# A change to a kernel

A Trainium2 kernel in Tile. Each change is traced through the code before it is run; then its result is given, and at the end why.

## The kernel

This version passes the check below. Parts that the changes do not touch are left out, as marked.

~~~python
import itertools
import math
from contextlib import ExitStack
import numpy as np
import concourse.bass as bass
import concourse.tile as tile
from concourse import mybir
from concourse.masks import make_identity
from concourse._compat import with_exitstack
F32 = mybir.dt.float32
AF = mybir.ActivationFunctionType
ALU = mybir.AluOpType
AX = mybir.AxisListType
PSUM = bass.MemoryType.PSUM
P = 128
EPS = 1e-5
NUM_HEADS = 16
HEAD_DIM = 32
N_GROUP = 4
TOPK_GROUP = 2
TOP_K = 2
def rope_table(seq_len, dim):
    pos = np.arange(seq_len, dtype=np.float32)[:, None]
    div = np.exp(np.arange(0, dim, 2, dtype=np.float32) * np.float32(-math.log(10000.0) / dim))
    angle = (pos * div.astype(np.float32)).astype(np.float64)
    pe = np.zeros((seq_len, dim), dtype=np.float32)
    pe[:, 0::2] = np.sin(angle)
    pe[:, 1::2] = np.cos(angle)
    return np.ascontiguousarray(pe.T)
# ... lines 30 to 58 left out
):
    nc = tc.nc
    B, S, D = x.shape
    NE, _, INTER = w_up.shape
    HID = shared_up.shape[1]
    NT = S // P
    NK = D // P
    NI = INTER // P
    NH = HID // P
    NGRP = NUM_HEADS // 4
    SCALE = 1.0 / math.sqrt(HEAD_DIM)
    GSZ = NE // N_GROUP
    HALF = S // 2
    T = B * S
    I32, U32 = mybir.dt.int32, mybir.dt.uint32
    const = ctx.enter_context(tc.tile_pool(name="const", bufs=1))
    small = ctx.enter_context(tc.tile_pool(name="small", bufs=4))
    sh = ctx.enter_context(tc.tile_pool(name="sh", bufs=1))
    ps_o = ctx.enter_context(tc.tile_pool(name="ps_o", bufs=8, space=PSUM))
    dram = ctx.enter_context(tc.tile_pool(name="dram", bufs=1, space=bass.MemoryType.DRAM))
    sb = ctx.enter_context(tc.tile_pool(name="sb", bufs=1))
    until_routed = ExitStack()
    at = until_routed.enter_context(tc.tile_pool(name="at", bufs=1))
    REGION = T + P
    NTILES = (TOP_K * T) // P + NE - 1
    W, NUMBER = D + 2 * NE, D + NE
    table = dram.tile([NE * REGION + P, W], F32, name="table")
    sums = [dram.tile([T + P, D], F32, name=f"sums_{i}") for i in range(2)]
    def load_rows(src, b, name):
        t = sh.tile([P, NT, D], F32, tag="x", name=f"{name}_{b}")
        for i in range(NT):
            nc.sync.dma_start(t[:, i, :], src[b, i * P : (i + 1) * P, :])
        return t
    xs, res = {0: load_rows(x, 0, "x")}, {}
    BLK = HEAD_DIM
    NB = P // BLK
    NV = 2
    NP = 4 - NV
    none = at.tile([P, NB, NV, NT, BLK], F32, tag="pB", name="none")
    none = none.rearrange("p j h c q -> p (j h c q)")[:, 0:W]
    nc.vector.memset(none, 0.0)
    nc.gpsimd.iota(none[:, NUMBER : NUMBER + 1], pattern=[[0, 1]], base=T, channel_multiplier=1,
                   allow_small_or_imprecise_dtypes=True)
    nc.sync.dma_start(table[NE * REGION :, :], none)
    none = table[NE * REGION :, :]
    ao = at.tile([P, NT, W], F32, name="ao")
    nc.gpsimd.memset(ao[:, :, NUMBER + 1 :], 0.0)
    numbers = sb.tile([P, B * NT], F32, name="numbers")
    nc.gpsimd.iota(numbers, pattern=[[P, B * NT]], base=0, channel_multiplier=1,
                   allow_small_or_imprecise_dtypes=True)
    experts_ = sb.tile([P, NE], F32, name="experts")
    nc.gpsimd.iota(experts_, pattern=[[1, NE]], base=0, channel_multiplier=0,
                   allow_small_or_imprecise_dtypes=True)
    ident = const.tile([P, P], F32, name="ident")
    make_identity(nc, ident)
    eps_t = const.tile([P, 1], F32, name="eps_t")
    nc.vector.memset(eps_t, EPS)
    nc.scalar.preload_act_table_set("natural_log_exp_and_others")
    def chunked(src, name, pool):
        t = pool.tile([P, src.shape[0] // P, src.shape[1]], F32, name=name)
        nc.sync.dma_start(t, src.rearrange("(c p) n -> p c n", p=P))
        return t
    def column(src, name):
        t = at.tile([P, 1], F32, name=name)
        nc.sync.dma_start(t, src.rearrange("(p o) -> p o", o=1))
        return t
    def on_all_partitions(src, name):
        n = src.shape[0]
        t = at.tile([P, n], F32, name=name)
        nc.sync.dma_start(t, src.partition_broadcast(P))
        return t
    def content_weights(w, b, name):
        wt = at.tile([P, D], F32, name=f"w_{name}")
        nc.sync.dma_start(wt, w)
        bt = at.tile([P, NGRP], F32, name=f"b_{name}")
        with nc.allow_non_contiguous_dma(reason="a bias of 2 KB, once"):
            nc.sync.dma_start(bt, b.rearrange("(m p) -> p m", p=P))
        return wt, bt
    def rope_weights(w, b, name):
        wt = at.tile([P, NK, HEAD_DIM], F32, name=f"w_{name}")
        nc.sync.dma_start(wt, w.rearrange("(c p) d -> p c d", p=P))
        bt = at.tile([P, 1], F32, name=f"b_{name}")
        for s in range(4):
            nc.sync.dma_start(
                bt[s * HEAD_DIM : (s + 1) * HEAD_DIM, :], b.rearrange("(p o) -> p o", o=1)
            )
        return wt, bt
    wdkv, bdkv = chunked(w_dkv, "wdkv", at), column(b_dkv, "bdkv")
    wdq, bdq = chunked(w_dq, "wdq", at), column(b_dq, "bdq")
    wkr, bkr = rope_weights(w_kr, b_kr, "kr")
    wqr, bqr = rope_weights(w_qr, b_qr, "qr")
    pe = at.tile([P, S], F32, name="pe")
    for s in range(4):
        nc.sync.dma_start(pe[s * HEAD_DIM : (s + 1) * HEAD_DIM, :], pe_t)
    wuk, buk = content_weights(w_uk, b_uk, "uk")
    wuq, buq = content_weights(w_uq, b_uq, "uq")
    for t in (wuq, buq, wqr, bqr):
        nc.vector.tensor_scalar(t, t, SCALE, None, ALU.mult)
    wuv = at.tile([P, D], F32, name="wuv")
    nc.sync.dma_start(wuv, w_uv)
    buv = at.tile([P, NK], F32, name="buv")
    with nc.allow_non_contiguous_dma(reason="a bias of 2 KB, once"):
        nc.sync.dma_start(buv, b_uv.rearrange("(m p) -> p m", p=P))
    wo = chunked(w_o, "wo", at)
    bo = on_all_partitions(b_o, "bo")
    wr = chunked(w_router_t, "wr", at)
    ebias = on_all_partitions(e_bias, "ebias")
    tri = const.tile([P, NE, NE], F32, name="tri")
    nc.vector.memset(tri, 0.0)
    for i in range(1, NE):
        nc.vector.memset(tri[:, i, 0:i], 1.0)
    wsd = const.tile([P, NH, D], F32, name="wsd")
    wsu = const.tile([P, NK, HID], F32, name="wsu")
    slots = [const.tile([P, NT, TOP_K], I32, name=f"slots_{b}") for b in range(B)]
    counts = [const.tile([P, NE], F32, name=f"counts_{i}") for i in range(B + 1)]
    ones = const.tile([P, P], F32, name="ones")
    nc.vector.memset(ones, 1.0)
    nc.vector.memset(counts[0], 0.0)
    earlier = const.tile([P, P], F32, name="earlier")
    nc.gpsimd.memset(earlier, 1.0)
    nc.gpsimd.affine_select(
        out=earlier, in_=earlier, pattern=[[1, P]], compare_op=ALU.is_gt, fill=0.0,
        base=0, channel_multiplier=-1,
    )
    eR = const.tile([P, NE], F32, name="eR")
    nc.gpsimd.iota(eR, pattern=[[REGION, NE]], base=P, channel_multiplier=0,
                   allow_small_or_imprecise_dtypes=True)
    def norm_stats(rows, name):
        n = len(rows)
        mv = small.tile([P, n, 2], F32, tag="mv", name=f"mv_{name}")
        for i, r in enumerate(rows):
            st = small.tile([P, 6], F32, tag="st", name=f"st_{name}_{i}")
            nc.vector.bn_stats(st, r)
            nc.vector.bn_aggr(mv[:, i, :], st)
        rstd = small.tile([P, n], F32, tag="rstd", name=f"rstd_{name}")
        nc.scalar.activation(rstd, mv[:, :, 1], AF.Ln, bias=eps_t)
        nc.scalar.activation(rstd, rstd, AF.Exp, scale=-0.5)
        t = small.tile([P, n], F32, tag="newton", name=f"newton_{name}")
        nc.vector.tensor_tensor(t, rstd, rstd, ALU.mult)
        nc.vector.scalar_tensor_tensor(t, mv[:, :, 1], EPS, t, ALU.add, ALU.mult)
        nc.vector.tensor_scalar(t, t, -0.5, 1.5, ALU.mult, ALU.add)
        nc.vector.tensor_tensor(rstd, rstd, t, ALU.mult)
        off = small.tile(list(rstd.shape), F32, tag="off", name=f"off_{name}")
        nc.vector.scalar_tensor_tensor(off, mv[:, :, 0], -1.0, rstd, ALU.mult, ALU.mult)
        return rstd, off
    def normalize(dst, src, rstd, off, i):
        nc.scalar.activation(
            dst, src, AF.Identity, bias=off[:, i : i + 1], scale=rstd[:, i : i + 1]
        )
    def turn_rows(rows, dstT, i, name):
        pt = ps_o.tile([P, NK, P], F32, tag="o", name=f"pt_{name}_{i}")
        for k in range(NK):
            nc.tensor.transpose(pt[:, k, :], rows[:, i, k * P : (k + 1) * P], ident)
        nc.scalar.copy(dstT[:, :, i * P : (i + 1) * P], pt)
    xnT, lat, vs, kq = {}, {}, {}, {}
    def norm_x(b):
        rstd, off = norm_stats([xs[b][:, i, :] for i in range(NT)], f"a{b}")
        for i in range(NT):
            normalize(xs[b][:, i, :], xs[b][:, i, :], rstd, off, i)
    def turn_x(b, i):
        if i == 0:
            xnT[b] = sh.tile([P, NK, S], F32, tag="xnT", name=f"xnT_{b}")
        turn_rows(xs[b], xnT[b], i, f"a{b}")
        if i == NT - 1:
            del xs[b]
    def project(b, what):
        w, bias = {"ckv": (wdkv, bdkv), "cq": (wdq, bdq)}[what]
        ps = ps_o.tile([P, S], F32, tag="o", name=f"ps_{what}_{b}")
        for k in range(NK):
            nc.tensor.matmul(
                ps, lhsT=w[:, k, :], rhs=xnT[b][:, k, :], start=(k == 0), stop=(k == NK - 1)
            )
        t = at.tile([P, S], F32, tag=what, name=f"{what}_{b}")
        nc.scalar.activation(t, ps, AF.Identity, bias=bias)
        lat[b, what] = t
    def project_rope(b):
        ps = ps_o.tile([P, S], F32, tag="o", name=f"ps_rope_{b}")
        for k in range(NK):
            for s, w in enumerate((wkr, wkr, wqr, wqr)):
                nc.tensor.matmul(
                    ps[s * HEAD_DIM : (s + 1) * HEAD_DIM, :],
                    lhsT=w[:, k, :],
                    rhs=xnT[b][:, k, :],
                    start=(k == 0),
                    stop=(k == NK - 1),
                )
        half = P // 2
        for i, (what, bias) in enumerate((("kr", bkr), ("qr", bqr))):
            r = slice(i * half, (i + 1) * half)
            t = at.tile([P, S], F32, tag=what, name=f"{what}_{b}")[0:half, :]
            nc.vector.scalar_tensor_tensor(t, ps[r, :], bias[r, :], pe[r, :], ALU.add, ALU.mult)
            lat[b, what] = t
    def rope_scores(b, a):
        tiles = []
        for qt in (2 * a, 2 * a + 1):
            ps = ps_o.tile([P, S], F32, tag="o", name=f"ps_rope_{b}_{qt}")
            r0 = qt % 2 * HEAD_DIM
            nc.tensor.matmul(
                ps,
                lhsT=lat[b, "qr"][r0 : r0 + HEAD_DIM, qt * P : (qt + 1) * P],
                rhs=lat[b, "kr"][r0 : r0 + HEAD_DIM, :],
                start=True,
                stop=True,
            )
            tiles.append(ps)
        for qt, ps in zip((2 * a, 2 * a + 1), tiles):
            rope[b, qt] = at.tile([P, S], F32, tag="rope", name=f"rope_{b}_{qt}", bufs=NT)
            nc.scalar.copy(rope[b, qt], ps)
    def values(b, i):
        if i == 0:
            vs[b] = at.tile([P, NT, D], F32, tag="v", name=f"v_{b}")
        ps = ps_o.tile([P, D], F32, tag="o", name=f"ps_v_{b}_{i}")
        nc.tensor.matmul(
            ps, lhsT=lat[b, "ckv"][:, i * P : (i + 1) * P], rhs=wuv, start=True, stop=True
        )
        nc.scalar.copy(vs[b][:, i, :], ps)
    def heads(b, m):
        got = []
        for w, bias, c, tag in (
            (wuk, buk, lat[b, "ckv"], "k"),
            (wuq, buq, lat[b, "cq"], "q"),
        ):
            ps = ps_o.tile([P, S], F32, tag="o", name=f"ps_{tag}_{b}_{m}")
            nc.tensor.matmul(ps, lhsT=w[:, m * P : (m + 1) * P], rhs=c, start=True, stop=True)
            t = at.tile([P, S], F32, tag=tag, name=f"{tag}_{b}_{m}", bufs=2)
            nc.scalar.activation(t, ps, AF.Identity, bias=bias[:, m : m + 1])
            got.append(t)
        kq[b, m] = got
    NSTEP = NGRP * NT
    rope, probs, pTs, ctxs, dens, wides = {}, {}, {}, {}, {}, {}
    last_max, last_turn = {}, []
    turned = [
        dram.tile([P, NB, NV * NT * BLK], F32, name=f"turned_{i}") for i in range(NT)
    ]
    def scores(b, g):
        m, qt = divmod(g, NT)
        k, q = kq[b, m]
        tiles, order = {}, [*range(NP, 4), *range(NP)]
        for h in order:
            tiles[h] = ps_o.tile([P, S], F32, tag="o", name=f"s_{b}_{g}_{h}")
            r0 = h * HEAD_DIM
            nc.tensor.matmul(
                tiles[h],
                lhsT=q[r0 : r0 + HEAD_DIM, qt * P : (qt + 1) * P],
                rhs=k[r0 : r0 + HEAD_DIM, :],
                start=True,
                stop=True,
            )
        pb = at.tile([P, NV, S], F32, tag="pb", name=f"pb_{b}_{g}")
        pr = [pb[:, h, :] for h in range(NV)]
        if NP:
            p = at.tile([P, NP, S], F32, tag="p", name=f"p_{b}_{g}", bufs=2)
            pr = [p[:, h, :] for h in range(NP)] + pr
        nmax = small.tile([P, 4], F32, tag="nmax", name=f"nmax_{b}_{g}")
        if qt == 0:
            dens[b, m] = small.tile([P, NT, 4], F32, tag="den", name=f"den_{b}_{m}")
        for h in order:
            p_h = pr[h]
            last_max[b, g] = nc.vector.tensor_tensor_reduce(
                out=p_h,
                in0=tiles[h],
                in1=rope[b, qt],
                scale=-1.0,
                scalar=3.0e38,
# ... lines 323 to 328 left out
            nc.scalar.activation(
                p_h,
                p_h,
                AF.Exp,
                bias=nmax[:, h : h + 1],
                scale=-1.0,
                accum_out=dens[b, m][:, qt, h : h + 1],
            )
        probs[b, g] = pr, pb
    def in_order(ins, behind, reason):
        tc.add_manual_dep(
            ins.ins,
            behind.ins.name,
            mybir.DependencyInfo(mybir.DependencyClass.NoSync, mybir.DependencyReason.SCHED_ONLY),
            reason=reason,
        )
    def by_vector(b, m):
        return (b, m) != (B - 1, NGRP - 1)
    def turned_probs(b, m):
        if (b, m) not in pTs:
            pT = NP and at.tile([P, NP, NT, S], F32, tag="pT", name=f"pT_{b}_{m}")
            pTb = at.tile([P, NT * NB, NV, NT, BLK], F32, tag="pTb", name=f"pTb_{b}_{m}")
            pTs[b, m] = pT, pTb
        return pTs[b, m]
    def keys_first(b, g, hs):
        m, qt = divmod(g, NT)
        for h in hs:
            pr = probs[b, g][0][h]
            pt = ps_o.tile([P, NT, P], F32, tag="o", name=f"pt_{b}_{g}_{h}")
            for c in range(NT):
                nc.tensor.transpose(pt[:, c, :], pr[:, c * P : (c + 1) * P], ident)
            pT, pTb = turned_probs(b, m)
            if h < NP:
                to = pT[:, h, :, qt * P : (qt + 1) * P]
            else:
                to = pTb[:, qt * NB : (qt + 1) * NB, h - NP].rearrange("p i c q -> p c i q")
                pt = pt.rearrange("p c (i q) -> p c i q", q=BLK)
            if (NP - 1 - h) % 2 == 0:
                nc.scalar.copy(to, pt)
            else:
                nc.vector.tensor_copy(to, pt)
    def blocks(b, g):
        pb, last = probs[b, g][1], last_max.pop((b, g))
        pB = at.tile([P, NB, NV, NT, BLK], F32, tag="pB", name=f"pB_{b}_{g}")
        for h in range(0, NV, 2):
            hs = slice(h, min(h + 2, NV))
            turn = nc.vector.transpose(
                pB[:, :, hs].rearrange("p j h c q -> p (h c) j q"),
                pb[:, hs].rearrange("p h (c j q) -> p (h c) j q", j=NB, q=BLK),
            )
            in_order(turn, last, "the exponentials take a while")
        last_turn.append(turn)
        to = turned[g % NT].rearrange("(j k) i x -> i k j x", k=BLK)
        for i in range(NB):
            nc.sync.dma_start(
                to[i], pB[i * BLK : (i + 1) * BLK].rearrange("k j h c q -> k j (h c q)")
            )
    def put_together(b, g):
        m, qt = divmod(g, NT)
        to = turned_probs(b, m)[1][:, qt * NB : (qt + 1) * NB]
        return nc.sync.dma_start(to.rearrange("p i h c q -> p i (h c q)"), turned[qt])
    def denominators(b, m):
        rden = small.tile([P, NT, 4], F32, tag="rden", name=f"rden_{b}_{m}")
        nc.vector.reciprocal(rden, dens.pop((b, m)))
        wide = at.tile([P, NT, P], F32, tag="wide", name=f"wide_{b}_{m}")
        nc.gpsimd.tensor_copy(
            wide.rearrange("p t (h d) -> p t h d", h=4),
            rden.unsqueeze(3).to_broadcast([P, NT, 4, HEAD_DIM]),
        )
        wides[b, m] = wide
    def turn_denominators(b, m, pt=None):
        wide = wides.pop((b, m))
        if pt is None:
            pt = ps_o.tile([P, NT, P], F32, tag="o", name=f"pt_d_{b}_{m}")
        for i in range(NT):
            nc.tensor.transpose(pt[:, i, :], wide[:, i, :], ident)
        ctxs[b, m] = at.tile([P, S], F32, tag="ctx", name=f"ctx_{b}_{m}", bufs=NGRP)
        nc.scalar.copy(ctxs[b, m], pt.rearrange("p t q -> p (t q)"))
    def weighted_sum(b, m, ps=None):
        if ps is None:
            ps = ps_o.tile([P, S], F32, tag="o", name=f"o_{b}_{m}")
        pT, pTb = pTs.pop((b, m))
        for c in range(NT):
            for h in range(4):
                r0 = h * HEAD_DIM
                col = (4 * m + h) * HEAD_DIM
                to = ps[r0 : r0 + HEAD_DIM, :]
                nc.tensor.matmul(
                    to if h < NP else to.rearrange("p (n q) -> p n q", q=BLK),
                    lhsT=vs[b][:, c, col : col + HEAD_DIM],
                    rhs=pT[:, h, c, :] if h < NP else pTb[:, :, h - NP, c, :],
                    start=(c == 0),
                    stop=(c == NT - 1),
                )
        nc.vector.tensor_tensor(ctxs[b, m], ps, ctxs[b, m], ALU.mult)
    def bias_out():
        wide = at.tile([P, NK, P], F32, tag="wide", name="wide_b")
        ps = ps_o.tile([P, D], F32, tag="o", name="ps_bias")
        for k in range(NK):
            nc.gpsimd.tensor_copy(wide[:, k, :], buv[:, k : k + 1].to_broadcast([P, P]))
            nc.tensor.matmul(
                ps, lhsT=wide[:, k, :], rhs=wo[:, k, :], start=(k == 0), stop=(k == NK - 1)
            )
        nc.vector.tensor_tensor(bo, bo, ps, ALU.add)
    xT, sc_, chosen_ = {}, {}, {}
    def project_out(b, i):
        if i == 0:
            res[b] = load_rows(x, b, "res")
        ps = ps_o.tile([P, D], F32, tag="o", name=f"ps_ao_{b}_{i}")
        for c in range(NK):
            out_of_group(ps, b, c, i)
        nc.vector.tensor_tensor(ao[:, i, 0:D], ps, bo, ALU.add)
    def store_x(b, i, rows):
        stored[b, i] = nc.sync.dma_start(out[b, i * P : (i + 1) * P, :], rows)
    stored = {}
    def residual(b):
        rows = [ao[:, i, 0:D] for i in range(NT)]
        rstd, off = norm_stats(rows, f"o{b}")
        for i, r in enumerate(rows):
            normalize(r, r, rstd, off, i)
            xb = res[b][:, i, :]
            nc.vector.tensor_tensor(xb, xb, r, ALU.add)
            store_x(b, i, xb)
    def norm_f(b):
        rstd, off = norm_stats([res[b][:, i, :] for i in range(NT)], f"f{b}")
        for i in range(NT):
            normalize(ao[:, i, 0:D], res[b][:, i, :], rstd, off, i)
        del res[b]
    def turn_f(b, i):
        if i == 0:
            xT[b] = sh.tile([P, NK, S], F32, tag="xT", name=f"xT_{b}", bufs=2)
        turn_rows(ao, xT[b], i, f"f{b}")
    def last_sequence(prev, fill):
        b = B - 1
        xT[b] = sh.tile([P, NK, S], F32, tag="xnT", name=f"xT_{b}")
        pt_den = ps_o.tile([P, NT, P], F32, tag="o", name=f"pt_d_{b}_last")
        ps_ctx = ps_o.tile([P, S], F32, tag="o", name=f"o_{b}_last")
        acc = [None] * NT
        def most(i):
            acc[i] = ps_o.tile([P, D], F32, tag="o", name=f"ps_acc_{i}")
            nc.tensor.matmul(acc[i], lhsT=ones[0:1, :], rhs=bo[0:1, :], start=True, stop=False)
            for c in range(NK - 1):
                out_of_group(acc[i], b, c, i)
        denominators(b, NGRP - 1)
        for i in range(2):
            most(i)
        keys_first(*prev, range(4))
        turn_denominators(b, NGRP - 1, pt_den)
        weighted_sum(b, NGRP - 1, ps_ctx)
        for i in range(NT):
            if i > 1:
                most(i)
            out_of_group(acc[i], b, NK - 1, i)
        for i in range(NT):
            ps, row, xb = acc[i], ao[:, i, 0:D], res[b][:, i, :]
# ... lines 484 to 488 left out
        for i in range(NT):
            turn_rows(ao, xT[b], i, f"f{b}")
            if i > 0:
                logits(b, i - 1)
            if i < NT - 1:
                fill(1.7)
        logits(b, NT - 1)
        sigmoid(b)
        groups(b)
# ... lines 498 to 503 left out
    def out_of_group(ps, b, c, i):
        nc.tensor.matmul(
            ps,
            lhsT=ctxs[b, c][:, i * P : (i + 1) * P],
            rhs=wo[:, c, :],
            start=(c == 0 and b < B - 1),
            stop=(c == NK - 1),
        )
    def top(values, n, k, per, name):
# ... lines 513 to 515 left out
        gt = sb.tile(shape, F32, tag=f"gt{n}", name=f"gt_{name}")
        nc.vector.tensor_tensor(gt, other, this, ALU.is_gt)
        eq = sb.tile(shape, F32, tag=f"eq{n}", name=f"eq_{name}")
        nc.vector.tensor_tensor(eq, other, this, ALU.is_equal)
        before = tri[:, 0:n, 0:n].unsqueeze(1).to_broadcast(shape)
        nc.vector.tensor_tensor(eq, eq, before, ALU.mult)
        nc.vector.tensor_tensor(gt, gt, eq, ALU.add)
        chosen = sb.tile([P, per, n], F32, tag=f"chosen{n}", name=f"chosen_{name}", bufs=2)
        nc.vector.tensor_reduce(chosen, gt, AX.X, ALU.add)
        nc.vector.tensor_scalar(chosen, chosen, float(k), None, ALU.is_lt)
        return chosen
    def logits(b, i):
        if i == 0:
            ps = ps_o.tile([P, S], F32, tag="o", name=f"ps_r_{b}")
            sc_[b] = ps[:, 0 : NT * NE].rearrange("p (t e) -> p t e", e=NE)
        for k in range(NK):
            nc.tensor.matmul(
                sc_[b][:, i, :],
                lhsT=xT[b][:, k, i * P : (i + 1) * P],
                rhs=wr[:, k, :],
                start=(k == 0),
                stop=(k == NK - 1),
            )
    def sigmoid(b):
        sc = sb.tile([P, NT, NE], F32, tag="sc", name=f"sc_{b}")
        nc.scalar.activation(sc, sc_[b], AF.Exp, scale=-1.0)
        nc.vector.tensor_scalar(sc, sc, 1.0, None, ALU.add)
        nc.vector.reciprocal(sc, sc)
        sc_[b] = sc
    def groups(b):
        sc = sc_[b]
        s = sb.tile([P, NT, NE], F32, tag="sm", name=f"s_{b}")
        nc.vector.tensor_tensor(s, sc, ebias.unsqueeze(1).to_broadcast([P, NT, NE]), ALU.add)
        assert GSZ == 4
        sg = s.rearrange("p t (g e) -> p (t g) e", e=GSZ)
        two = sb.tile([P, NT * N_GROUP, 6], F32, tag="two", name=f"two_{b}")
# ... lines 552 to 554 left out
        gs = sb.tile([P, NT, N_GROUP], F32, tag="gs", name=f"gs_{b}")
        nc.vector.tensor_reduce(gs.rearrange("p t g -> p (t g)"), two, AX.X, ALU.max)
        gm = top(gs, N_GROUP, TOPK_GROUP, NT, f"g_{b}")
        gmb = gm.rearrange("p t g -> p (t g)").unsqueeze(2).to_broadcast([P, NT * N_GROUP, GSZ])
        nc.vector.tensor_tensor(sg, sg, gmb, ALU.mult)
        nc.vector.tensor_scalar(sg, sg, 0.0, None, ALU.add)
        chosen_[b] = (s, sb.tile([P, NT, NE], F32, tag="chosen", name=f"chosen_{b}"))
    def experts(b):
        s, chosen = chosen_[b]
        best = sb.tile([P, NT, 8], F32, tag="best", name=f"best_{b}")
        where = sb.tile([P, NT, 8], U32, tag="where", name=f"where_{b}")
# ... lines 566 to 568 left out
        nth = sb.tile([P, NT, TOP_K], F32, tag="nth", name=f"nth_{b}")
        nc.vector.tensor_copy(nth, where[:, :, 0:TOP_K])
        shape = [P, NT, NE]
        second = sb.tile(shape, F32, tag="mine", name=f"second_{b}")
        for j, t in enumerate((chosen, second)):
            nc.vector.tensor_tensor(
                t, experts_.unsqueeze(1).to_broadcast(shape),
# ... lines 576 to 578 left out
    def weights(b):
        chosen = chosen_[b][1]
        comb = ao[:, :, D:NUMBER]
        nc.vector.tensor_tensor(comb, chosen, sc_[b], ALU.mult)
        total = sb.tile([P, NT], F32, tag="total", name=f"total_{b}")
        nc.vector.tensor_reduce(total, comb, AX.X, ALU.add)
        nc.vector.tensor_scalar(total, total, 1e-20, None, ALU.add)
        nc.vector.reciprocal(total, total)
        last = nc.vector.tensor_tensor(
            comb, comb, total.unsqueeze(2).to_broadcast([P, NT, NE]), ALU.mult
        )
        number = nc.vector.tensor_copy(
# ... lines 591 to 593 left out
    def assign(b):
        chosen = chosen_[b][1]
        cum = sb.tile([P, NT + 1, NE], F32, tag="cum", name=f"cum_{b}")
# ... lines 597 to 599 left out
        ps = ps_o.tile([P, S], F32, tag="o", name=f"ps_pos_{b}")
        pos = ps[:, 0 : (NT + 1) * NE].rearrange("p (t e) -> p t e", e=NE)
        nc.tensor.matmul(pos, lhsT=ones, rhs=cum, start=True, stop=False)
        nc.tensor.matmul(pos[:, 0:NT, :], lhsT=earlier, rhs=chosen, start=False, stop=True)
        nc.vector.tensor_tensor(counts[b + 1], pos[:, NT, :], counts[b], ALU.add)
        base = sb.tile([P, NE], F32, tag="base", name=f"base_{b}")
        nc.vector.tensor_tensor(base, counts[b], eR, ALU.add)
        slot = sb.tile([P, NT, NE], F32, tag="slot", name=f"slot_{b}")
# ... lines 608 to 610 left out
        mine = sb.tile([P, NT, NE], F32, tag="mine", name=f"mine_{b}")
        nc.vector.tensor_tensor(mine, slot, chosen, ALU.mult)
        pl = sb.tile([P, NT, TOP_K], F32, tag="place", name=f"place_{b}")
        total = sb.tile([P, NT], F32, tag="stotal", name=f"stotal_{b}")
# ... lines 615 to 618 left out
    def unordered(put):
        tc.declare_no_dep(put.ins, group="scatter", reason="the scatters write different rows")
        tc.add_to_no_dep_group("scatter", put.ins)
    def scatter(idx, src):
        unordered(
            nc.gpsimd.indirect_dma_start(
                out=table[:, :],
                out_offset=bass.IndirectOffsetOnAxis(ap=idx, axis=0),
                in_=src,
                in_offset=None,
            )
        )
    def load_shared():
        for w, src in ((wsu, shared_up), (wsd, shared_down)):
            yield nc.sync.dma_start(w, src.rearrange("(c p) n -> p c n", p=P))
    def clear():
        todo = [(1, c) for c in range(T // P + 1)] + [(0, T // P)]
        todo += [(0, c) for c in range((2 * B - LATE) * NT // 2, B * NT)]
        todo += [(None, e) for e in range(NE)]
        for i, c in todo:
            if i is None:
                yield nc.sync.dma_start(table[c * REGION : c * REGION + P, :], none)
            else:
                yield nc.sync.dma_start(sums[i][c * P : (c + 1) * P, :], none[:, 0:D])
    def send(b, i):
        for j in range(TOP_K):
            scatter(slots[b][:, i, j : j + 1], ao[:, i, :])
    hT, ysum = {}, {}
    def shared_up_chunk(b, a, i):
        if i == 0:
            hT[b] = sh.tile([P, NH, HALF], F32, tag="hT", name=f"hT_{b}_{a}")
        ps = ps_o.tile([P, S], F32, tag="o", name=f"h_{b}_{a}_{i}")
# ... lines 651 to 660 left out
    def shared_down_tile(b, a, t, half, finish):
        c = b * NT + 2 * a + t
        if half == 0:
            ysum[c] = ps_o.tile([P, D], F32, tag="o", name=f"y_{b}_{a}_{t}")
# ... lines 665 to 674 left out
    def store_shared(ps, c):
        y = sh.tile([P, D], F32, tag="ysh", name=f"ysh_{c}")
        nc.scalar.copy(y, ps)
        nc.sync.dma_start(sums[0][c * P : (c + 1) * P, :], y)
    UP, DOWN = 1.72, 3.43
    def shared_list(k, finish):
        b, a = divmod(k, 2)
        got = [(UP, lambda i=i: shared_up_chunk(b, a, i)) for i in range(NH)]
        got += [
            (DOWN, lambda t=t, i=i: shared_down_tile(b, a, t, i, finish))
            for t in range(NT // 2)
            for i in range(2)
        ]
        return got
    def plan():
        n = counts[B]
        t = sb.tile([P, NE], I32, tag="base", name="tiles_i")
        nc.vector.tensor_scalar(t, n, float(P - 1), None, ALU.add)
        nc.vector.tensor_scalar(t, t, P.bit_length() - 1, None, ALU.logical_shift_right)
        tiles = sb.tile([P, NE], F32, tag="sc", name="tiles")
        nc.vector.tensor_copy(tiles, t)
        ends = sb.tile([P, NE, NE], F32, tag="slot", name="ends")
# ... lines 697 to 699 left out
        first = sb.tile([P, NE], F32, tag="sm", name="first")
        nc.vector.tensor_reduce(first, ends, AX.X, ALU.add)
        last = sb.tile([P, NE], F32, tag="chosen", name="last")
        nc.vector.tensor_tensor(last, first, tiles, ALU.add)
        got = sb.tile([P, 3], F32, tag="stotal", name="got")
        cmp = sb.tile([P, NE], F32, tag="mine", name="cmp")
# ... lines 706 to 721 left out
        spread = at.tile([P, NT, P], F32, tag="wide", name="spread")[:, 0:3]
        for i in range(3):
            nc.vector.tensor_scalar(spread[:, i, :], ident, got[:, i : i + 1], None, ALU.mult)
        ps = ps_o.tile([P, S], F32, tag="o", name="ps_plan")[:, 0 : 3 * P]
# ... lines 726 to 728 left out
        expert = sb.tile([P, NTILES], F32, tag="expert", name="expert")
        nc.vector.tensor_copy(expert, ps[:, 0:NTILES])
        lists = sb.tile([P, 3, NTILES], I32, tag="lists", name="lists")
# ... lines 732 to 736 left out
        row = sb.tile([P, NTILES], F32, tag="row", name="row")
# ... lines 738 to 746 left out
    NBUF = 3
    def routed(rt, lists, expert):
        xg, xgT, hg, share, to = {}, {}, {}, {}, {}
        sets = []
        for i in range(NBUF):
            sets.append((
                rt.tile([P, NK, INTER], F32, name=f"set_up_{i}"),
                rt.tile([P, NI, D], F32, name=f"set_down_{i}"),
            ))
        def fetch_rows(j):
            row = nc.sync.value_load(lists[0:1, 0, j : j + 1], min_val=0, max_val=NE * REGION)
            xg[j] = rt.tile([P, W], F32, tag="xg", name=f"xg_{j}", bufs=4)
            nc.sync.dma_start(xg[j], table[bass.ds(row, P), :])
        def fetch_weights(j):
            e = nc.sync.value_load(lists[0:1, 1, j : j + 1], min_val=0, max_val=NE - 1)
            load = nc.sync.value_load(lists[0:1, 2, j : j + 1], min_val=0, max_val=1)
            wu, wd = sets[j % NBUF]
            nc.sync.dma_start(
                wu, w_up[bass.ds(e, 1)].rearrange("o (c p) i -> p (o c) i", p=P), cond=load
            )
            nc.sync.dma_start(
                wd, w_down[bass.ds(e, 1)].rearrange("o (c p) d -> p (o c) d", p=P), cond=load
            )
        def turn(j):
            pt = ps_o.tile([P, NK, P], F32, tag="o", name=f"pt_g_{j}")
            for k in range(NK):
                nc.tensor.transpose(pt[:, k, :], xg[j][:, k * P : (k + 1) * P], ident)
            xgT[j] = rt.tile([P, NK, P], F32, tag="xgT", name=f"xgT_{j}", bufs=4)
            nc.scalar.copy(xgT[j], pt)
            each = rt.tile([P, NE], F32, tag="each", name=f"each_{j}", bufs=2)
            share[j] = rt.tile([P, 1], F32, tag="share", name=f"share_{j}", bufs=4)
# ... lines 778 to 781 left out
            to[j] = rt.tile([P, 1], I32, tag="to", name=f"to_{j}", bufs=6)
            nc.vector.tensor_copy(to[j], xg[j][:, NUMBER : NUMBER + 1])
        def up(j):
            ph = ps_o.tile([P, S], F32, tag="o", name=f"hg_{j}")
# ... lines 786 to 794 left out
            h = rt.tile([P, NI * P], F32, tag="hgT", name=f"hgT_{j}", bufs=4)
# ... lines 796 to 798 left out
        def down(j):
            py = ps_o.tile([P, D], F32, tag="o", name=f"yg_{j}")
            for i in range(NI):
                nc.tensor.matmul(
                    py,
                    lhsT=hg[j][:, i * P : (i + 1) * P],
# ... lines 805 to 808 left out
            y = rt.tile([P, D], F32, tag="y", name=f"y_{j}", bufs=4)
            nc.vector.tensor_scalar(y, py, share[j], None, ALU.mult)
            nc.gpsimd.indirect_dma_start(
                out=sums[j % 2][:, :],
                out_offset=bass.IndirectOffsetOnAxis(ap=to[j], axis=0),
# ... lines 814 to 817 left out
        AHEAD = 3
# ... lines 819 to 834 left out
    SLOTS, LEAD = 10, 9
    def rows_of(t, c):
        return t[c * P : (c + 2) * P, :].rearrange("(t p) d -> p t d", p=P)
    def load_sums(c):
        acc_[c] = end.tile([P, 2, 2, D], F32, tag="end", name=f"end_{c}", bufs=SLOTS)
        for i in range(2):
            nc.sync.dma_start(acc_[c][:, i], rows_of(sums[i], c))
    def complete(c, tiles=(0, 1), shared=None):
        acc = acc_[c][:, 0]
        k = slice(tiles[0], tiles[-1] + 1)
        nc.vector.tensor_tensor(acc[:, k], acc[:, k], acc_[c][:, 1, k], ALU.add)
        if shared is not None:
            nc.vector.tensor_tensor(acc[:, tiles[0]], acc[:, tiles[0]], shared, ALU.add)
        rstd, off = norm_stats([acc[:, t] for t in tiles], f"y{c}_{tiles[0]}")
        for i, t in enumerate(tiles):
            normalize(acc[:, t], acc[:, t], rstd, off, i)
        b, i = divmod(c, NT)
        rows = out[b, (i + tiles[0]) * P : (i + tiles[-1] + 1) * P, :]
        add = nc.gpsimd.dma_start(
            rows.rearrange("(t p) d -> p t d", p=P), acc[:, k], accum_op=ALU.add
        )
        for t in tiles:
            tc.add_manual_dep(
# ... lines 858 to 862 left out
    LATE = 3
    BUDGET = 5.4
    MM = 0.858
    waiting = []
    def beside(b, g):
        now, e, n = [], b - 1, b + 1
        add = lambda cost, f, *args: now.append((cost, lambda: f(*args)))
        if e >= 0:
            if g in (2, 3):
                for i in (2 * g - 4, 2 * g - 3):
                    add(4 * MM, project_out, e, i)
            if g == 4:
                add(0, residual, e)
            if g == 5:
                add(0, norm_f, e)
            if g == 6:
                for i in range(NT):
                    add(0.44, turn_f, e, i)
            if g == 7:
                for i in range(NT):
                    add(0.9, logits, e, i)
                add(0, sigmoid, e)
                add(0, groups, e)
            if g == 8:
                add(0, experts, e)
            if g == 9:
                add(0, weights, e)
            if g == 10:
                add(0.5, assign, e)
            if g in (11, 12):
                for i in (2 * g - 22, 2 * g - 21):
                    add(0, send, e, i)
        if b < B:
            m, r = divmod(g, NT)
            if g == 0:
                add(MM, rope_scores, b, 1)
            if g == 1:
                for i in range(NT):
                    add(MM, values, b, i)
            if r == 2 and m + 1 < NGRP:
                add(2 * MM, heads, b, m + 1)
        if n < B:
            if g == 6:
                now.append((0, lambda: xs.__setitem__(n, load_rows(x, n, "x"))))
            if g == 8:
                add(0, norm_x, n)
            if g in (9, 10):
                for i in (2 * g - 18, 2 * g - 17):
                    add(0.44, turn_x, n, i)
            if g == 11:
                add(4 * MM, project, n, "cq")
            if g == 12:
                add(4 * MM, project, n, "ckv")
            if g == 13:
                add(4 * MM, project_rope, n)
            if g == 14:
                add(2 * MM, heads, n, 0)
            if g == 15:
                add(MM, rope_scores, n, 0)
        return now
    with tc.manual_schedule(engines={mybir.EngineType.PE}):
        norm_x(0)
        for i in range(NT):
            turn_x(0, i)
        for what in ("ckv", "cq"):
            project(0, what)
        project_rope(0)
        heads(0, 0)
        rope_scores(0, 0)
        def fill(room):
            while waiting and room > 0:
                cost, f, _ = waiting.pop(0)
                f()
                room -= cost
# ... lines 937 to 939 left out
        for b in range(B):
            for g in range(NSTEP):
                scores(b, g)
                now = beside(b, g)
                spent = sum(cost for cost, _ in now)
                at_hand = (b, g // NT - 1) if g >= NT else (b - 1, NGRP - 1)
                sum_up = g % NT == 1 and at_hand in pTs
                spent += 4 * MM * sum_up
                if g % NT == 0 and at_hand in dens:
                    denominators(*at_hand)
                    now.append((0.44, lambda h=at_hand: turn_denominators(*h)))
                room = min(max(room, -1.0), 1.7) + BUDGET - spent
                more = []
                while waiting and (room > 0 or g == 5 and waiting[0][2] < 2 * b - 4):
                    more.append(waiting.pop(0)[0:2])
                    room -= more[-1][0]
                if sum_up:
                    before, now, more = (more if g == 1 else now + more), (now if g == 1 else []), []
                    for cost, f in before:
                        f()
                    weighted_sum(*at_hand)
                if prev is not None:
                    keys_first(*prev, range(NP))
                    if by_vector(prev[0], prev[1] // NT):
                        moved = put_together(*prev)
                if by_vector(b, g // NT):
                    blocks(b, g)
                for cost, f in now + more:
                    f()
                if not by_vector(b, g // NT) and g < NSTEP - 1:
                    keys_first(b, g, range(NP, 4))
                prev = b, g
                if g == 7 and b > 0:
                    for k in (2 * b - 2, 2 * b - 1):
                        if k < 2 * B - LATE:
                            waiting += [(*w, k) for w in shared_list(k, store_shared)]
                if (b > 0 or g in (6, 9)) and moved is not None:
                    for ins in itertools.islice(spare, 1):
                        in_order(ins, moved, "others are waited for")
                if b == B - 1 and g == 11:
                    res[b] = load_rows(x, b, "res")
        while waiting[0][0] == UP:
# ... lines 982 to 987 left out
    for k in range(2 * B - LATE, 2 * B):
        def one(ps, c):
            complete(c - c % 2, (c % 2,), ps)
        for n, (cost, f) in enumerate(shared_list(k, one)):
            items.append((f, 2 * k if n == NH + 3 else None))
            if len(items) > 6 and n % 2 == 1:
                c = next(early, None)
                if c is not None:
                    items.append((lambda c=c: complete(c), c))
    assert next(early, None) is None
    order = [c for _, c in items if c is not None]
    acc_ = {}
    until_tail = ExitStack()
    rt = until_tail.enter_context(tc.tile_pool(name="rt", bufs=1))
# ... lines 1002 to 1004 left out
    end = ctx.enter_context(tc.tile_pool(name="end", bufs=1))
    with tc.manual_schedule(engines={mybir.EngineType.PE, mybir.EngineType.SP}):
        n = 0
        for f, c in [(None, None)] * LEAD + items:
            if f is not None:
                f()
            if (f is None or c is not None) and n < len(order):
                load_sums(order[n])
                n += 1
_INS = [
# ... lines 1015 to 1022 left out
def kernel(**inputs):
# ... lines 1024 to 1027 left out
    def give(name, a):
        arrays[name] = np.ascontiguousarray(a)
        args.append(
            nc.dram_tensor(name, a.shape, mybir.dt.from_np(a.dtype), kind="ExternalInput").ap()
        )
    for name in _INS:
        a = np.asarray(inputs[name])
        give(f"in_{name}_dram", a.T if name == "L0_ffn_router_weight" else a)
    shape = tuple(inputs["L0_attn_x"].shape)
    give("pe_dram", rope_table(shape[1], HEAD_DIM))
    args.append(nc.dram_tensor("out_0_dram", shape, F32, kind="ExternalOutput").ap())
    with tile.TileContext(nc) as tc:
        sandwich_kernel(tc, *args)
    r = run_bass_kernel_spmd(nc, [arrays], core_ids=[0])
    return r.results[0]["out_0_dram"]
~~~

## The check

Each version is built for the chip and then run in the instruction-level simulator with its race detector on. The run must end, and the outputs must be finite and agree with the reference within bounds. A version can fail by a data race, a semaphore race, a deadlock, NaN or inf, wrong values, a read of memory that it has not written, or a refusal by the build. The simulator fills memory that was never written with NaN and refuses most reads of bytes that still belong to an earlier tile. Tile gives a tile its slot at its first write; tiles of one tag take their slots in the order in which the code first writes them, while other ready work may be reordered; a deadlock over slots is found when the kernel is built.

## Change 1, to the kernel above

~~~diff
--- before.py
+++ after.py
@@ -134,25 +134,24 @@
         with nc.allow_non_contiguous_dma(reason="a bias of 2 KB, once"):
             nc.sync.dma_start(bt, b.rearrange("(m p) -> p m", p=P))
         return wt, bt
-    def rope_weights(w, b, name):
+    brope = at.tile([P, 1], F32, name="b_rope")
+    def rope_weights(w, b, s, name):
         wt = at.tile([P, NK, HEAD_DIM], F32, name=f"w_{name}")
         nc.sync.dma_start(wt, w.rearrange("(c p) d -> p c d", p=P))
-        bt = at.tile([P, 1], F32, name=f"b_{name}")
-        for s in range(4):
-            nc.sync.dma_start(
-                bt[s * HEAD_DIM : (s + 1) * HEAD_DIM, :], b.rearrange("(p o) -> p o", o=1)
-            )
-        return wt, bt
+        nc.sync.dma_start(
+            brope[s * HEAD_DIM : (s + 1) * HEAD_DIM, :], b.rearrange("(p o) -> p o", o=1)
+        )
+        return wt
     wdkv, bdkv = chunked(w_dkv, "wdkv", at), column(b_dkv, "bdkv")
     wdq, bdq = chunked(w_dq, "wdq", at), column(b_dq, "bdq")
-    wkr, bkr = rope_weights(w_kr, b_kr, "kr")
-    wqr, bqr = rope_weights(w_qr, b_qr, "qr")
-    pe = at.tile([P, S], F32, name="pe")
-    for s in range(4):
+    wkr = rope_weights(w_kr, b_kr, 2, "kr")
+    wqr = rope_weights(w_qr, b_qr, 3, "qr")
+    pe = at.tile([P // 2, S], F32, name="pe")
+    for s in range(2):
         nc.sync.dma_start(pe[s * HEAD_DIM : (s + 1) * HEAD_DIM, :], pe_t)
     wuk, buk = content_weights(w_uk, b_uk, "uk")
     wuq, buq = content_weights(w_uq, b_uq, "uq")
-    for t in (wuq, buq, wqr, bqr):
+    for t in (wuq, buq, wqr, brope[3 * HEAD_DIM :, :]):
         nc.vector.tensor_scalar(t, t, SCALE, None, ALU.mult)
     wuv = at.tile([P, D], F32, name="wuv")
     nc.sync.dma_start(wuv, w_uv)
@@ -161,7 +160,14 @@
         nc.sync.dma_start(buv, b_uv.rearrange("(m p) -> p m", p=P))
     wo = chunked(w_o, "wo", at)
     bo = on_all_partitions(b_o, "bo")
-    wr = chunked(w_router_t, "wr", at)
+    wr = at.tile([P, NK, BLK], F32, name="wr")
+    nc.gpsimd.memset(wr, 0.0)
+    nc.sync.dma_start(wr[:, :, 0:NE], w_router_t.rearrange("(c p) n -> p c n", p=P))
+    parts = at.tile([P, NE], F32, name="parts")
+    for c in range(NK):
+        r = slice(c * BLK, c * BLK + NE)
+        nc.vector.tensor_copy(parts[c * BLK : (c + 1) * BLK, :],
+                              ident[c * BLK : (c + 1) * BLK, r])
     ebias = on_all_partitions(e_bias, "ebias")
     tri = const.tile([P, NE, NE], F32, name="tri")
     nc.vector.memset(tri, 0.0)
@@ -233,26 +239,32 @@
         lat[b, what] = t
     def project_rope(b):
         ps = ps_o.tile([P, S], F32, tag="o", name=f"ps_rope_{b}")
-        for k in range(NK):
-            for s, w in enumerate((wkr, wkr, wqr, wqr)):
+        for k in range(0, NK, 2):
+            for s in range(4):
+                c = k + s // 2
                 nc.tensor.matmul(
                     ps[s * HEAD_DIM : (s + 1) * HEAD_DIM, :],
-                    lhsT=w[:, k, :],
-                    rhs=xnT[b][:, k, :],
+                    lhsT=(wkr, wqr)[s % 2][:, c, :],
+                    rhs=xnT[b][:, c, :],
                     start=(k == 0),
-                    stop=(k == NK - 1),
+                    stop=(k + 2 >= NK),
                 )
         half = P // 2
-        for i, (what, bias) in enumerate((("kr", bkr), ("qr", bqr))):
-            r = slice(i * half, (i + 1) * half)
-            t = at.tile([P, S], F32, tag=what, name=f"{what}_{b}")[0:half, :]
-            nc.vector.scalar_tensor_tensor(t, ps[r, :], bias[r, :], pe[r, :], ALU.add, ALU.mult)
+        both = at.tile([P, S], F32, tag="wide", name=f"both_{b}")[0:half, :]
+        nc.scalar.activation(both, ps[half:, :], AF.Identity, bias=brope[half:, :])
+        nc.vector.tensor_tensor(both, ps[0:half, :], both, ALU.add)
+        for i, what in enumerate(("kr", "qr")):
+            r = slice(i * HEAD_DIM, (i + 1) * HEAD_DIM)
+            t = at.tile([P, S], F32, tag=what, name=f"{what}_{b}")
+            nc.vector.tensor_tensor(t[0:HEAD_DIM, :], both[r, :], pe[r, :], ALU.mult)
+            for s in range(1, 4 if b > 0 else 1):
+                nc.sync.dma_start(t[s * HEAD_DIM : (s + 1) * HEAD_DIM, :], t[0:HEAD_DIM, :])
             lat[b, what] = t
-    def rope_scores(b, a):
+    def rope_scores(b, qts):
         tiles = []
-        for qt in (2 * a, 2 * a + 1):
+        for qt in qts:
             ps = ps_o.tile([P, S], F32, tag="o", name=f"ps_rope_{b}_{qt}")
-            r0 = qt % 2 * HEAD_DIM
+            r0 = qt * HEAD_DIM if b > 0 else 0
             nc.tensor.matmul(
                 ps,
                 lhsT=lat[b, "qr"][r0 : r0 + HEAD_DIM, qt * P : (qt + 1) * P],
@@ -261,7 +273,7 @@
                 stop=True,
             )
             tiles.append(ps)
-        for qt, ps in zip((2 * a, 2 * a + 1), tiles):
+        for qt, ps in zip(qts, tiles):
             rope[b, qt] = at.tile([P, S], F32, tag="rope", name=f"rope_{b}_{qt}", bufs=NT)
             nc.scalar.copy(rope[b, qt], ps)
     def values(b, i):
@@ -343,7 +355,7 @@
             reason=reason,
         )
     def by_vector(b, m):
-        return (b, m) != (B - 1, NGRP - 1)
+        return b > 0 and (b, m) != (B - 1, NGRP - 1)
     def turned_probs(b, m):
         if (b, m) not in pTs:
             pT = NP and at.tile([P, NP, NT, S], F32, tag="pT", name=f"pT_{b}_{m}")
@@ -532,9 +544,27 @@
             nc.tensor.matmul(
                 sc_[b][:, i, :],
                 lhsT=xT[b][:, k, i * P : (i + 1) * P],
-                rhs=wr[:, k, :],
+                rhs=wr[:, k, 0:NE],
                 start=(k == 0),
                 stop=(k == NK - 1),
+            )
+    def partial_logits(b):
+        ps = ps_o.tile([P, S], F32, tag="o", name=f"ps_rp_{b}")
+        for k in range(NK):
+            nc.tensor.matmul(
+                ps[k * BLK : (k + 1) * BLK, :], lhsT=wr[:, k, :], rhs=xT[b][:, k, :],
+                start=True, stop=True,
+            )
+        t = at.tile([P, S], F32, tag="wide", name=f"rp_{b}")
+        nc.scalar.copy(t, ps)
+        sc_[b] = t
+    def sum_logits(b):
+        t = sc_[b]
+        ps = ps_o.tile([P, S], F32, tag="o", name=f"ps_r_{b}")
+        sc_[b] = ps[:, 0 : NT * NE].rearrange("p (t e) -> p t e", e=NE)
+        for i in range(NT):
+            nc.tensor.matmul(
+                sc_[b][:, i, :], lhsT=t[:, i * P : (i + 1) * P], rhs=parts, start=True, stop=True
             )
     def sigmoid(b):
         sc = sb.tile([P, NT, NE], F32, tag="sc", name=f"sc_{b}")
@@ -878,9 +908,9 @@
             if g == 6:
                 for i in range(NT):
                     add(0.44, turn_f, e, i)
+                add(MM, partial_logits, e)
             if g == 7:
-                for i in range(NT):
-                    add(0.9, logits, e, i)
+                add(0.9, sum_logits, e)
                 add(0, sigmoid, e)
                 add(0, groups, e)
             if g == 8:
@@ -894,8 +924,8 @@
                     add(0, send, e, i)
         if b < B:
             m, r = divmod(g, NT)
-            if g == 0:
-                add(MM, rope_scores, b, 1)
+            if g == 0 and b == 0:
+                add(2 * MM, rope_scores, b, (2, 3))
             if g == 1:
                 for i in range(NT):
                     add(MM, values, b, i)
@@ -914,11 +944,11 @@
             if g == 12:
                 add(4 * MM, project, n, "ckv")
             if g == 13:
-                add(4 * MM, project_rope, n)
+                add(2 * MM, project_rope, n)
             if g == 14:
                 add(2 * MM, heads, n, 0)
             if g == 15:
-                add(MM, rope_scores, n, 0)
+                add(MM, rope_scores, n, range(NT))
         return now
     with tc.manual_schedule(engines={mybir.EngineType.PE}):
         norm_x(0)
@@ -928,7 +958,7 @@
             project(0, what)
         project_rope(0)
         heads(0, 0)
-        rope_scores(0, 0)
+        rope_scores(0, (0, 1))
         def fill(room):
             while waiting and room > 0:
                 cost, f, _ = waiting.pop(0)
@@ -943,7 +973,8 @@
                 now = beside(b, g)
                 spent = sum(cost for cost, _ in now)
                 at_hand = (b, g // NT - 1) if g >= NT else (b - 1, NGRP - 1)
-                sum_up = g % NT == 1 and at_hand in pTs
+                late = by_vector(*at_hand)
+                sum_up = g % NT == late and at_hand in pTs
                 spent += 4 * MM * sum_up
                 if g % NT == 0 and at_hand in dens:
                     denominators(*at_hand)
@@ -953,7 +984,7 @@
                 while waiting and (room > 0 or g == 5 and waiting[0][2] < 2 * b - 4):
                     more.append(waiting.pop(0)[0:2])
                     room -= more[-1][0]
-                if sum_up:
+                if sum_up and late:
                     before, now, more = (more if g == 1 else now + more), (now if g == 1 else []), []
                     for cost, f in before:
                         f()
@@ -966,7 +997,9 @@
                     blocks(b, g)
                 for cost, f in now + more:
                     f()
-                if not by_vector(b, g // NT) and g < NSTEP - 1:
+                if sum_up and not late:
+                    weighted_sum(*at_hand)
+                if not by_vector(b, g // NT) and (b, g) != (B - 1, NSTEP - 1):
                     keys_first(b, g, range(NP, 4))
                 prev = b, g
                 if g == 7 and b > 0:
~~~

### Trace

1. The diff, in order.
   - One `brope` [P,1] replaces two bias tiles. `rope_weights` fills quadrant 2 or 3 of it. `pe` has 64 partitions. The SCALE loop takes `brope[96:]`.
   - `wr` becomes [P,NK,32], zeroed by gpsimd, with columns 0:NE loaded. `parts` [P,NE] is cut from `ident`.
   - `project_rope` splits K over quadrant pairs, uses `both` (tag "wide") and copies `kr`/`qr` by DMA for b>0.
   - `rope_scores` takes a list of `qts`, with r0 = qt*32 for b>0.
   - `by_vector` is False for b=0.
   - `partial_logits` (tag "wide") and `sum_logits` replace `logits` in `beside`.
   - `beside`: new costs and rope calls.
   - Main loop: `late`, an earlier `weighted_sum` for b=0, and a wider `keys_first` condition.

2. Sizes. NK = NGRP = 4 from D = 512. `assert GSZ == 4` with N_GROUP 4 gives NE = 16. `range(NT)` with row groups 32*qt, and the existing [P,NT,P] tiles beside [P,S] ones, fit S = 512, NT = 4.

3. Are all rows of `brope` that are read written? Readers are `brope[half:, :]` and `brope[96:, :]`. DMAs write 64..95 with b_kr and 96..127 with b_qr, and the multiply scales 96..127 in place, after its load in code order. Rows 0..63 are unwritten and nobody names them.

4. `project_rope` by hand. k=0: s=0 gives wkr chunk 0 to quadrant 0, s=1 wqr chunk 0 to quadrant 1, s=2 wkr chunk 1 to quadrant 2, s=3 wqr chunk 1 to quadrant 3. k=2: chunks 2,2,3,3, with stop since 4>=4. Do four `start=True` in one bank erase each other? The Trainium skill (PSUM) says the clear covers the bank only in the quadrants the matmul writes, so each start stays in its own quadrant.
   Lower rows hold even chunks, upper rows odd chunks. ACT puts the upper half plus bias into `both` 0..63: kr at 0..31, qr at 32..63, matching the lower half. The add then gives the full sums. `both[r]` and `pe[r]` start at the same partition, 0 or 32, so the skill's VectorE quadrant hazard does not arise. One input of the add is PSUM, also legal.

5. `rope_scores`. b=0: only rows 0..31 of kr and qr are written (`range(1, 1)` is empty) and r0 = 0 for every qt. b>0: DMAs fill rows 32, 64 and 96 from rows 0:32, source and destination disjoint, with the wait supplied by Tile. qt=3 reads rows 96..127 of both operands. Do different row groups meet in one bank? Each qt writes its own PSUM tile, so they do not.
   `rope` has 4 slots. At g=15 all four tiles of n are written, after `scores(b,15)` in the code, whose DVE reads rope[b,3]; the matmuls behind that read are already earlier on PE. Nothing circular. For b=0, qts (2,3) follow `scores(0,0)`, and qt=2 is first read at g=2.

6. Router sums. `wr` columns 16..31 are zero, so `ps` rows 32k+16..32k+31 are zero and not unwritten. `partial_logits` has one matmul per quadrant, M=32. The copy reads 128 written rows. `parts` rows 32c+j have a one at column j for j<16; for j≥16 the ident columns 32c..32c+15 give zeros. The product is the sum over four chunks: the same logits. The four `start=True` in `sum_logits` clear each other's bits, but each group is one matmul, so no later add depends on them. `sc_` goes from SBUF tile to PSUM view before `sigmoid`. `logits` in the last sequence reads `wr[:, k, 0:NE]`, still loaded.

7. Tag "wide", one slot: can a use wait on a later one? For b>0: denominators at g=0, read at g=0; g=4 likewise; `rp` written at g=6, read at g=7; denominators g=8 and g=12, each read in its own step; `both` at g=13, read at once by DVE. Next use is g=0. Each last reader precedes the next writer in code order. `both_0` is consumed before any denominators. `bias_out`'s call site is unprinted, but it contains its own reader.

8. `weighted_sum` for b=0. g=3 ends with `keys_first(0,3,{2,3})`. At g=4: denominators(0,0), late=False, sum_up as 4%4==0 and (0,0) is in `pTs`. `keys_first(0,3,{0,1})` runs, then `now` with `turn_denominators`, then `weighted_sum(0,0)`. ctx exists, and all four heads and four qt are complete. Only afterwards does `keys_first(0,4,{2,3})` open pTb for m=1, so the single slot is freed earlier on PE.
   Turn to b=1, g=0: the new condition lets g=15 of b=0 run its heads 2,3; heads 0,1 follow at (1,0), then weighted_sum(0,3). `values(1,i)` comes at g=1, after vs[0] was read. `put_together(1,0)` fills pTb from (1,1) onward, after the pop.
   b=1, g=5: late=True, weighted_sum before keys_first, the earlier path. Last sequence: late is True for m=2 at g=13, and `(B-1,15)` is still skipped for heads 2,3.

9. Does `pb` clash for b=0? `keys_first(0,g,{2,3})` reads it at the end of step g; `scores(0,g+1)` rewrites it after. h=2 goes to DVE and h=3 to ACT; both write distinct pTb slices.

10. `moved` stays unset in b=0. At g=6 the test is `moved is not None`; its initial value lies in left-out lines. With None, the two spare items of b=0 slip. At (1,0) prev is not by_vector, so consumption starts at (1,1): `wsu`, then `wsd` at (1,2), ahead of shared work queued after g=7. Demand is 2 + (4B+1) + 1 + 6 + 16 = 4B+26; supply is 16(B-1)-1. For B=4 that is 42 against 47; larger B has more room. B is not printed, and a drain may be unprinted. `last_turn` is also longer empty; its reader is not printed either, though it was already empty at the first step.

11. Space: `wr` grows by 256 B per partition, `parts` adds 64, and one bias tile goes. The total cannot be formed without HID; growth is about 0.3 KiB.

12. Weighing: no certain fault appears. Residual risks are the unprinted initial `moved`, the reader of `last_turn`, and tight SBUF. The riskiest new access is the row-group read of kr/qr at 96..127, closed by `for s in range(1, 4 if b > 0 else 1)` pairing with `r0 = qt * HEAD_DIM if b > 0 else 0`. The forecast is a pass.

Verdict before the run: it passes the check (chance of passing: 79 in 100).

### Result

The version passed the check.

## Why change 1 passed

A near version read memory that it had not written, or went out of bounds:

~~~text
RuntimeError: Attempt to read data for sbuf tensor pTb_0_3_1044 (id: 154) accessed memory that's potentially conflicting with
  - pTb_0_2_793 (line 362, id: 131)
~~~

From that version to this one:

~~~diff
--- before.py
+++ after.py
@@ -974,5 +974,6 @@
                 spent = sum(cost for cost, _ in now)
                 at_hand = (b, g // NT - 1) if g >= NT else (b - 1, NGRP - 1)
-                sum_up = g % NT == 1 and at_hand in pTs
+                late = by_vector(*at_hand)
+                sum_up = g % NT == late and at_hand in pTs
                 spent += 4 * MM * sum_up
                 if g % NT == 0 and at_hand in dens:
@@ -984,5 +985,5 @@
                     more.append(waiting.pop(0)[0:2])
                     room -= more[-1][0]
-                if sum_up:
+                if sum_up and late:
                     before, now, more = (more if g == 1 else now + more), (now if g == 1 else []), []
                     for cost, f in before:
@@ -997,5 +998,7 @@
                 for cost, f in now + more:
                     f()
-                if not by_vector(b, g // NT) and g < NSTEP - 1:
+                if sum_up and not late:
+                    weighted_sum(*at_hand)
+                if not by_vector(b, g // NT) and (b, g) != (B - 1, NSTEP - 1):
                     keys_first(b, g, range(NP, 4))
                 prev = b, g
~~~

The easiest place to break is the set of key blocks for query tile 3 of the last head group of sequence 0. With `by_vector` false for b=0, `blocks` and `put_together` no longer fill `pTb`; only `keys_first(b, g, range(NP, 4))` writes heads 2 and 3. `weighted_sum(0, 3)` reads all of `pTb`, so that call must also run at g=15.

`(b, g) != (B - 1, NSTEP - 1)` allows it: only the final step of the last sequence is skipped, and there `last_sequence` calls `keys_first(*prev, range(4))`. In the next step, (1,0), only `range(NP)` is done for `prev`.

The near version still had `g < NSTEP - 1`. For (0,15) nobody wrote the qt=3 blocks of heads 2 and 3 in `pTb_0_3`. Its tag has one slot, which `pTb_0_2` held before. The message says just that: a read of `pTb_0_3_1044` met bytes still belonging to `pTb_0_2_793`. The rule is the check's: most reads of bytes that still belong to an earlier tile are refused.

The `late` lines move `weighted_sum` for b=0 to g%NT==0, ahead of the `keys_first` that opens the next `pTb`. The message does not point at them: it names a read of the new tile. No run shows them separated from the condition.

On a chip. No chip run of this version is shown, and a pass in the simulator leaves that open.

The trace in hindsight. Step 8 decided it: it saw that "the new condition lets g=15 of b=0 run its heads 2,3", that heads 0 and 1 follow at (1,0), and that `weighted_sum(0,3)` comes after both. It did not spell out that the old condition would leave part of `pTb_0_3` unwritten. The pass settles, for the simulator, the doubts of steps 10 and 11: the initial `moved`, the reader of `last_turn`, and SBUF space. Step 10 rested on left-out lines for those two names and on a guessed B for the 42 against 47.

To carry over. When a change moves a case from one writer of a tile to another, check that the new writer's guard covers that case's last step: a condition meant for the final sequence may skip the last blocks of every sequence newly sent down that path.
